# A change to a kernel

A Trainium2 kernel in raw Bass. Each change is traced through the code before it is run; then its result is given, and at the end why.

## The inputs

The reference program's inputs, by name, type and shape:

~~~text
x: float32 [8, 256, 128]
ctx_768: float32 [8, 256, 96]
L0_xattn_W_Q: float32 [128, 128]
L0_xattn_W_K: float32 [96, 128]
L0_xattn_W_V: float32 [96, 128]
L0_xattn_W_O: float32 [128, 128]
L0_xattn_ln_lat_g: float32 [128]
L0_xattn_ln_lat_b: float32 [128]
L0_xattn_ln_in_g: float32 [96]
L0_xattn_ln_in_b: float32 [96]
L0_ffn_W_r: float32 [128, 128]
L0_ffn_W_k: float32 [128, 128]
L0_ffn_W_v: float32 [128, 128]
L0_ffn_mu_r: float32 [128]
L0_ffn_mu_k: float32 [128]
L1_xattn_Wq: float32 [128, 128]
L1_xattn_bq: float32 [128]
L1_xattn_Wk: float32 [96, 128]
L1_xattn_bk: float32 [128]
L1_xattn_Wv: float32 [96, 128]
L1_xattn_bv: float32 [128]
L1_xattn_W1: float32 [128, 256]
L1_xattn_b1: float32 [256]
L1_xattn_W2: float32 [256, 128]
L1_xattn_b2: float32 [128]
L1_ffn_router_w: float32 [8, 128]
L1_ffn_w_gate: float32 [8, 256, 128]
L1_ffn_w_up: float32 [8, 256, 128]
L1_ffn_w_down: float32 [8, 128, 256]
L2_xattn_Wq: float32 [128, 128]
L2_xattn_bq: float32 [128]
L2_xattn_Wk: float32 [96, 128]
L2_xattn_bk: float32 [128]
L2_xattn_Wv: float32 [96, 128]
L2_xattn_bv: float32 [128]
L2_xattn_Wo: float32 [128, 128]
L2_xattn_bo: float32 [128]
L2_ffn_ln_g: float32 [128]
L2_ffn_ln_b: float32 [128]
L2_ffn_rW: float32 [128, 8]
L2_ffn_rb: float32 [8]
L2_ffn_W1: float32 [8, 128, 256]
L2_ffn_b1: float32 [8, 256]
L2_ffn_W2: float32 [8, 256, 128]
L2_ffn_b2: float32 [8, 128]
L3_xattn_ln1_g: float32 [128]
L3_xattn_ln1_b: float32 [128]
L3_xattn_ln2_g: float32 [96]
L3_xattn_ln2_b: float32 [96]
L3_xattn_Wq: float32 [128, 128]
L3_xattn_bq: float32 [128]
L3_xattn_Wk: float32 [96, 128]
L3_xattn_bk: float32 [128]
L3_xattn_Wv: float32 [96, 128]
L3_xattn_bv: float32 [128]
L3_xattn_Wo: float32 [128, 128]
L3_xattn_bo: float32 [128]
L3_ffn_gate_w: float32 [8, 128]
L3_ffn_w1: float32 [8, 128, 128]
L3_ffn_w2: float32 [8, 128, 128]
L3_ffn_w3: float32 [8, 128, 128]
L3_ffn_w1s: float32 [1, 128, 128]
L3_ffn_w2s: float32 [1, 128, 128]
L3_ffn_w3s: float32 [1, 128, 128]
~~~

## The kernel

This version passes the check below. Parts that the changes do not touch are left out, as marked.

~~~python
from contextlib import ExitStack
import math
import concourse.bass as bass
from concourse import mybir
import numpy as np
F32 = mybir.dt.float32
BF16 = mybir.dt.bfloat16
I32 = mybir.dt.int32
ALU = mybir.AluOpType
ACT = mybir.ActivationFunctionType
AX = mybir.AxisListType.X
P = 128
B = 8
T = 256
D = 128
C = 96
NT = B * T // P
EPS = 1e-5
NBLK = 4
BLK = B * T // NBLK
BT = BLK // P
# ... lines 22 to 30 left out
PACKS = {
# ... lines 32 to 41 left out
    "moe3": [("router", 8), ("w1", 9 * 128), ("w3", 9 * 128), ("w2", 9 * 128)],
# ... lines 43 to 48 left out
MOE = ("moe1", "moe2", "moe3")
SORTED = ("moe1", "moe2")
EXPERT = {"moe1": 768, "moe2": 512}
PARTS = 2
FIRST_PART = 4
PART = (range(0, 2 * FIRST_PART), range(2 * FIRST_PART, NT))
# ... lines 55 to 61 stand in the diff
TILES = (part_tiles(0), part_tiles(1))
ALL_TILES = sum(TILES)
AHEAD = 6
STORED_AFTER = 9
KEPT = 4
BACK = 16
SORT_STEPS = {
    "moe1": {"stats": ((-1, 3), (2, 3)), "rstd": ((-1, 4), (2, 4)), "norm": ((-1, 8), (2, 6)),
# ... lines 70 to 72 left out
    "moe2": {"stats": ((-2, 5), (-1, 5), (2, 5)), "rstd": ((-2, 7), (-1, 7), (2, 5)), "norm": ((-1, 0), (0, 0), (3, 5)),
# ... lines 74 to 76 left out
SEND_FROM = {"moe1": 12, "moe2": 7}
SEND_EVERY = {"moe1": 2, "moe2": 1}
ZERO_STEPS = range(-14, -2)
ZEROINGS = len(ZERO_STEPS) + 1
SORT_BEATS = {s: {"logits": -2, "top": -2, "pick": -2, "mark": -2, "rank": -1, "place": 0, "load": 3} for s in SORTED}
# ... lines 82 to 88 stand in the diff
TAKEN_OUT = -1e30
PIECES = {"moe1": 12, "moe2": 6}
SLOTS_TILE = 41
LOAD_STEPS = {"ctxt": -14, "moe1": -13, "att2": -1, "att3": 0}
# ... lines 93 to 115 left out
GROUPS = {"moe1": PART, "moe2": PART, "att3": tuple(range(t, t + BT) for t in range(0, NT, BT)),
# ... lines 117 to 222 left out
def build(nc, args, out):
    counts = Counts()
    done = counts.done
    with ExitStack() as ctx:
        def sb(name, shape, dt=F32):
            return ctx.enter_context(nc.sbuf_tensor(name, shape, dt))
        sem = {name: ctx.enter_context(nc.semaphore(name)) for name in EVENTS}
# ... lines 230 to 247 left out
        x_sb = sb("x_sb", [P, NT, D])
        ctx_sb = sb("ctx_sb", [P, NT, C])
        ctxt_sb = sb("ctxt_sb", [C, B * T])
# ... lines 251 to 255 left out
        def par(stage, name, rows=P):
            at = 0
            for n, w in PACKS[stage]:
                if n == name:
                    return pack[stage][0:rows, at:at + w]
                at += w
            raise KeyError(name)
# ... lines 263 to 267 left out
        stats = sb("stats", [P, NT, 6])
# ... lines 269 to 274 left out
        ct = sb("ct", [C, 2, T])
        qk = sb("qk", [P, 2, T])
        qk_rest = sb("qk_rest", [P, 2, T])
        qk_parts = sb("qk_parts", [P, 6, T], BF16)
# ... lines 279 to 285 stand in the diff
        exps = sb("exps", [P, RING, 2 * T])
        nd = sb("nd", [P, REGIONS, T])
        rden = sb("rden", [P, 2, 16])
        o = sb("o", [P, 2, D])
# ... lines 290 to 301 left out
        late = stack[0][:, :, :, :].rearrange("p h a t -> p (h a t)").bitcast(F32).rearrange("p (n t) -> p n t", t=BLK)
# ... lines 303 to 327 left out
        mix_w = {n: sb(f"mix_w{n}", [P, 2, P]) for n in ("wk", "wr")}
# ... lines 329 to 335 left out
        prob = exps[:, 2, :].rearrange("p (t k) -> p t k", t=2)
        pt = exps[:, 3, :]
        nbias = sb("nbias", [P, 2])
        den3 = sb("den3", [P, 2, 2])
        rden3 = sb("rden3", [P, 2, 2])
# ... lines 341 to 344 left out
        ps = ctx.enter_context(nc.psum_tensor("ps", [P, 8, 512], F32))
        TURN, SIDE = 4, 7
# ... lines 347 to 404 left out
        def mix_step(flow, g):
            return [b if flow == "att0" and valid(b) else None for b in (g - 4, g - 5, g - 6)]
        def logits_at(s, tiles):
            if s in SORTED:
                first = GROUPS[s][0 if tiles[0] in GROUPS[s][0] else 1][0]
                bank = TURN if s == "moe2" and first == 0 else SIDE
                return ps[:, bank, (tiles[0] - first) * E:(tiles[-1] + 1 - first) * E]
            bank = SIDE if tiles[0] in GROUPS[s][1] else 1 if s == "moe3" else 5
            return ps[:, bank, tiles[0] * E:(tiles[-1] + 1) * E]
        def turn_bank(s, i):
            return TURN_BANKS[s][i]
        def chunks_of(s):
            return CHUNKS[s] if s in SORTED else tuple(range(4 * i, 4 * i + 4) for i in range(4))
        def last_chunk(s, g):
# ... lines 419 to 424 stand in the diff
            return 2 * i + 1
        def wt_bank(s, i):
            return (2, 3, SIDE, SIDE)[i]
        def mix_at(what, heads):
# ... lines 429 to 432 left out
        def valid(b):
            return 0 <= b < B
        def wait(eng, name, stage, b, k=None):
            value = done(name, stage, b, k)
            if isinstance(value, int) and value <= 0:
                return
            eng.wait_ge(sem[name], value)
        def before(stage):
            names = [s for s in STAGES if s != "ffn0"]
            return names[names.index(stage) - 1] if names.index(stage) else None
        def after(stage):
            return STAGES[STAGES.index(stage) + 1]
        def wait_x(eng, stage):
            prev = before(stage)
            if prev:
                eng.wait_ge(sem["x_updated"], done("x_updated", prev, 99))
# ... lines 449 to 453 left out
        def ranks_at(s, g):
            n = len(GROUPS[s][g])
            bank, at = ((TURN if s == "moe2" else SIDE, P), (5, 0))[g]
# ... lines 457 to 498 left out
        def _(sp):
            xin = args["x"].rearrange("(n p) d -> p n d", p=P)
            cin = args["ctx"].rearrange("(n p) d -> p n d", p=P)
            sp.dma_start(x_sb[:, 0:2, :], xin[:, 0:2, :]).then_inc(loaded["x0"], 16)
# ... lines 503 to 505 left out
            sp.dma_start(x_sb[:, 2:, :], xin[:, 2:, :]).then_inc(loaded["x"], 16)
# ... lines 507 to 513 left out
            def load_at(g):
                if g == LOAD_STEPS["ctxt"]:
                    sp.dma_start(ctxt_sb[:, :], args["ctxt"]).then_inc(loaded["ctxt"], 16)
# ... lines 517 to 519 left out
            def load_tile(s, j):
                g, (i, landed) = part_of(j), ring(s, j, AHEAD)
                if j == PART_AT[g]:
                    for k in range(IN_FLIGHT):
                        sp.wait_ge(sent[k], sends_of(s, GROUPS[s][g][-1] + 1, k))
# ... lines 525 to 543 left out
            def store_output(s, j):
                i, landed = ring(s, j, KEPT)
                wait(sp, "y_ready", s, 0, j)
# ... lines 547 to 557 left out
            def spread_heads(s, p):
# ... lines 559 to 562 left out
                if (s, p) == EARLY:
                    wait(sp, "experts_ready", "moe1", 0)
# ... lines 565 to 575 left out
            for flow in FLOWS:
                if flow == "att2":
                    pass_tiles("moe1")
                for g, heads, (s, p), (sm, m), (sa, a), (sd, d), (sn, n) in steps_of(flow):
# ... lines 580 to 585 left out
                    if flow == "att2" and 1 <= p <= PIECES["moe2"]:
                        wait(sp, "y_psum", "moe1", 0)
# ... lines 588 to 594 left out
            pass_tiles("moe2")
            wait(sp, "y_psum", "moe2", 0)
            sp.dma_start(pack["moe3"][:, 0:cols["moe3"]], args["moe3"]).then_inc(loaded["moe3"], 16)
            def spread(first, last):
                at = slice(first * BLK, (last + 1) * BLK)
                wait(sp, "wt_ready", "moe3", 0, last)
# ... lines 601 to 603 left out
            def store(blk):
                wait(sp, "x_updated", "moe3", blk)
                sp.dma_start(out.rearrange("(n p) d -> p n d", p=P)[:, blk * BT:(blk + 1) * BT, :],
                             x_sb[:, blk * BT:(blk + 1) * BT, :]).then_inc(stored, 16)
# ... lines 608 to 623 left out
        def _(dve):
# ... lines 625 to 647 left out
                last.then_inc(sem["stats_taken"], 1)
# ... lines 649 to 665 left out
            def stats_all(s, g, tiles):
                if before(s) in SORTED:
                    wait(dve, "joined", before(s), 0, tiles[-1])
                elif tiles[-1] == NT - 1:
                    wait_x(dve, s)
                else:
                    wait(dve, "x_updated", before(s), tiles[-1] // 2)
                wait(dve, "rstd_ready", before(s), 99)
                for t in tiles:
                    last = dve.bn_stats(stats[:, t, :], x_sb[:, t, :])
                last.then_inc(sem["stats_taken"], 1)
                moments_all(s, g, tiles)
            def moments_all(s, g, tiles):
                wait(dve, "stats_taken", s, 0, g)
                for t in tiles:
                    last = dve.bn_aggr(moments[:, t, :], stats[:, t, :])
                last.then_inc(sem["moments_ready"], 1)
            def apply_all(s, g, tiles):
                wait(dve, "moments_ready", s, 0, g)
                wait(dve, "rstd_ready", s, 0, g)
                wait(dve, "zt_psum", before(s), 99)
                for t in tiles:
                    last = dve.tensor_scalar(z[:, t, :], x_sb[:, t, :], moments[:, t, 0:1], rstd[:, 0, t:t + 1],
                                             ALU.subtract, ALU.mult)
                    if t in [chunk[-1] for chunk in chunks_of(s)]:
                        last.then_inc(sem["z_ready"], 1)
# ... lines 692 to 700 left out
            def finish(s, d):
# ... lines 702 to 705 left out
                wait(dve, "ot_psum", s, d - 1)
                dve.tensor_tensor(o[:, :, :].rearrange("p t (h c) -> p t h c", h=nh), turned_view(s)[:, :, :, 0:dh],
                                  rden[:, :, 0:nh].unsqueeze(3).to_broadcast([P, 2, nh, dh]), ALU.mult)\
                    .then_inc(sem["o_ready"], 1)
            def residual(s, d):
                bias = s != "att0"
                wait(dve, "proj_psum", s, d)
                if bias:
                    wait(dve, "xb_ready", s, d)
                base = xb[:, :, :] if bias else x_sb[:, 2 * d:2 * d + 2, :]
                dve.tensor_tensor(x_sb[:, 2 * d:2 * d + 2, :],
                                  ps[:, ND, 2 * D:4 * D].rearrange("p (t c) -> p t c", t=2), base, ALU.add)\
                    .then_inc(sem["x_updated"], 1)
            def place_values(s, p):
                nh, dh = H[s], D // H[s]
                wait(dve, "v_psum", s, p)
# ... lines 722 to 737 left out
                last.then_inc(sem["v_ready"], 1)
            def beat(flow, step, u):
# ... lines 740 to 746 left out
                for st, b, h in due(flow, step, u, "m", row_beats):
# ... lines 748 to 751 left out
                    dve.tensor_reduce(negmax_of[b % 2][:, :, h:h + 1].rearrange("p t h -> p (t h)"),
                                      ps[:, h % 2, :].rearrange("p (t k) -> p t k", t=2),
                                      AX, ALU.max, negate=True).then_inc(sem["max_done"], 1)
                for st, b, _ in due(flow, step, u, "d", chain("finish")):
                    finish(st, b)
                if valid(p) and u == 1:
                    wait(dve, "qk_ready", s, p)
# ... lines 759 to 761 left out
                    dve.tensor_copy(qk_parts[:, 0:6:3, :], qk[:, :, :]).then_inc(sem["qk0_ready"], 1)
# ... lines 763 to 815 left out
            def mix_take_stats(f):
                s = "ffn0"
                wait(dve, "x_updated", "att0", f)
# ... lines 819 to 835 left out
            def scale_mix_weights():
                dve.wait_ge(loaded["ffn0"], 16)
                for n, mu in (("wk", "muk"), ("wr", "mur")):
# ... lines 839 to 841 left out
                for n in ("wk", "wr"):
                    last = dve.tensor_tensor(mix_w[n][:, 0, :], par("ffn0", n), mix_w[n][:, 1, :], ALU.subtract)
                last.then_inc(sem["mix_scaled"], 1)
            def single_head():
                s = "att3"
# ... lines 847 to 854 stand in the diff
                    dve.reciprocal(rden3[:, m % 2, :], den3[:, m % 2, :]).then_inc(sem["rden_ready"], 1)
                def average(d):
                    wait(dve, "rden_ready", s, d)
# ... lines 858 to 912 stand in the diff
                n = len(GROUPS[s][g])
                def chain(ins):
                    k = steps_taken.get(s, 0)
                    ins.then_inc(sem["route_steps"], 1)
# ... lines 917 to 922 left out
            def route_logits(s, g):
                chain, over, idx, lgg, rtg, rsg, wg = router_of(s, g)
                lp = logits_at(s, GROUPS[s][g]).rearrange("p (n e) -> p n e", e=E)
# ... lines 926 to 984 left out
            def place_tokens(s, g, part):
                chain, over, idx, e_all, rtg, rsg, wg = router_of(s, g)
                tiles, at = GROUPS[s][g], lists_of(s)
# ... lines 988 to 1022 left out
            def join_outputs(s, t):
                if t == GROUPS[s][1][0]:
                    take_shares(s, 1)
                if s == "moe2":
                    wait(dve, "x_plus", s, 0, 2 + t)
                for k in range(2):
                    n, landed = fetched(s, t, k)
                    dve.wait_ge(back_in[n], landed)
                    last = dve.scalar_tensor_tensor(out=x_sb[:, t, :], in0=back[:, n, :], scalar=share[:, k, t:t + 1],
                                                    in1=x_sb[:, t, :], op0=ALU.mult, op1=ALU.add)
                    if k == 0:
                        router_of(s, 0)[0](last)
                last.then_inc(sem["joined"], 1)
# ... lines 1036 to 1102 left out
                            dve.tensor_copy(y_kept[:, i, :], ps[:, 3 + j % 2, 0:D]).then_inc(sem["y_ready"], 1)
                        else:
                            b2 = par(s, "b2")[:, bass.ds(down_bias, D)]
                            dve.tensor_tensor(y_kept[:, i, :], ps[:, 3 + j % 2, 0:D], b2, ALU.add).then_inc(sem["y_ready"], 1)
# ... lines 1107 to 1152 left out
                        .then_inc(sem["x_updated"], 1)
# ... lines 1154 to 1163 left out
        def _(pool):
            def make_rstd_all(s, g, tiles):
                wait(pool, "moments_ready", s, 0, g)
                wait(pool, "z_ready", before(s), 99)
# ... lines 1168 to 1192 left out
            def add_bias(s, d):
                wait(pool, "mixed", "ffn0", 99) if s == "att1" and d == B - 1 else None
                wait(pool, "x_updated", s, d - 1)
                wait(pool, "joined", before(s), 0, 2 * d + 1) if before(s) in SORTED else None
                bo = par(s, "bo").unsqueeze(1).to_broadcast([P, 2, D])
                pool.tensor_tensor(xb[:, :, :], x_sb[:, 2 * d:2 * d + 2, :], bo, ALU.add).then_inc(sem["xb_ready"], 1)
# ... lines 1199 to 1327 left out
            for s in STAGES:
                if s in FLOWS:
                    attention(s)
                if s in ("ffn0", *ATT):
                    continue
                pool.wait_ge(loaded[s], whole(s))
                if s in SORTED:
                    sorted_tiles(s)
                    continue
                if s == "att3":
                    make_rstd_all(s, 1, GROUPS[s][1])
                    for t in range(2 * FETCHED_EARLY, NT):
                        for k in range(2):
                            fetch_output("moe2", t, k)
# ... lines 1342 to 1352 stand in the diff
                else:
                    make_rstd_all(s, 1, GROUPS[s][1])
        @block.scalar
        def _(act):
            act.wait_ge(const_ready, 2)
            def copy_turned(s, p):
# ... lines 1359 to 1361 left out
                if s == "att0":
                    wait(act, "v_psum", s, p - 1)
                    nc.scalar.activation(dst, ps[:, TURN, 0:T], ACT.Identity, bias=par(s, "xb"), scale=par(s, "xg"))
                    last = nc.scalar.activation(ct[:, 0, :], ps[0:C, TURN, T:2 * T], ACT.Identity, bias=par(s, "cb", C),
# ... lines 1366 to 1368 left out
                last.then_inc(sem["zt_ready"], 1)
            def copy_all(s, chunks=range(4)):
                if chunks[0] == 0:
                    act.wait_ge(loaded[s], whole(s))
                for i in chunks:
                    wait(act, "zt_psum", s, 0, turn_event(s, i))
                    wait(act, "qk_psum", before(s), 99) if s in MOE else None
                    chunk = chunks_of(s)[i]
                    dst = zt[:, chunk[0] // 2:chunk[-1] // 2 + 1, 1:1 + T]
                    src = ps[:, turn_bank(s, i), 0:len(chunk) * P].rearrange("p (b t) -> p b t", t=T)
                    if s in ("moe2", "att3"):
                        last = nc.scalar.activation(dst, src, ACT.Identity, bias=par(s, "xb"), scale=par(s, "xg"))
                    else:
                        last = nc.scalar.activation(dst, src, ACT.Copy)
                    last.then_inc(sem["zt_ready"], 1)
# ... lines 1384 to 1387 left out
            def fill_ones(i):
                ones = stack[i][MAXROW:MAXROW + 3, :, 1, :].bitcast(F32)
                half = neghalf[MAXROW:MAXROW + 3, 0, 0:1].unsqueeze(2).to_broadcast([3, 16, T // 2])
                nc.scalar.activation(ones, half, ACT.Copy, scale=-2.0 * TWO_ONES).then_inc(maxrow_ones, 1)
            def beat(flow, step, u):
# ... lines 1393 to 1405 left out
                if u == mix_at("turned", heads) and f2 is not None:
                    wait(act, "val_psum", "ffn0", f2)
                    wait(act, "gated", "ffn0", f2 - 1)
                    nc.scalar.activation(val, ps[:, TURN, T:2 * T], ACT.Copy, scale=0.5).then_inc(sem["val_ready"], 1)
# ... lines 1410 to 1428 left out
                for st, b, _ in due(flow, step, u, "d", chain("ot")):
                    wait(act, "ot_psum", st, b)
                    if st == "att1" and b > 0:
                        wait(act, "hid_psum", st, b - 1)
                    else:
                        wait(act, "proj_psum", st, b - 1)
                    nc.scalar.activation(ot[:, :], ps[:, ND, 0:T], ACT.Copy).then_inc(sem["ot_ready"], 1)
                for st, b, _ in due(flow, step, u, "d", chain("hid")):
                    if st == "att1":
                        wait(act, "hid_psum", st, b)
                        wait(act, "proj_psum", st, b - 1)
# ... lines 1440 to 1447 left out
                if u == 0 and valid(p):
                    wait(act, "qk_psum", s, p)
                    wait(act, "qkrest_ready", s, p - 1)
                    if s == "att0":
                        nc.scalar.activation(qk[:, :, :], ps[:, TURN, :].rearrange("p (a t) -> p a t", a=2),
                                             ACT.Copy).then_inc(sem["qk_ready"], 1)
                    else:
                        nc.scalar.activation(qk[:, 0, :], ps[:, qk_bank(s, p), 0:T], ACT.Identity, bias=par(s, "bq"))
                        nc.scalar.activation(qk[:, 1, :], ps[:, qk_bank(s, p), T:2 * T], ACT.Identity, bias=par(s, "bk"))\
                            .then_inc(sem["qk_ready"], 1)
# ... lines 1458 to 1483 left out
            def route_exp(s, g):
                ts = slice(GROUPS[s][g][0], GROUPS[s][g][-1] + 1)
                if s in SORTED:
                    wait(act, "picked", s, 0, g)
                    nc.scalar.activation(rs[3][:, ts], rs[1][:, ts], ACT.Exp).then_inc(sem["route_exp"], 1)
                    return
                wait(act, "route_exp_in", s, 0, g)
                nc.scalar.activation(lg[:, ts, :], rt[0][:, ts, :], ACT.Exp).then_inc(sem["route_exp"], 1)
# ... lines 1492 to 1495 left out
            def beside_first_block(s, e):
# ... lines 1497 to 1499 left out
                if e == 1:
                    copy_all(s, range(2, 4))
                if e == 3:
                    route_exp(s, 1)
                if e == 6:
                    copy_weights(s, 2)
                    copy_weights(s, 3)
# ... lines 1507 to 1514 stand in the diff
                s = "att3"
                scale = float(D) ** -0.5
                def copy_pt(d):
                    wait(act, "pt_psum", s, d)
                    wait(act, "pv_psum", s, d - 1)
# ... lines 1520 to 1562 stand in the diff
            def beside_last_tiles(e):
                first = EARLY[0]
                if e == 2:
                    act.wait_ge(loaded[first], 16)
# ... lines 1567 to 1571 left out
            def sorted_tiles(s):
                nc.scalar.activation(nbias[:, 0:1], neghalf[:, 0, 0:1], ACT.Silu if s == "moe1" else ACT.Gelu)
                copy_all(s, [len(CHUNKS[s]) - 1])
# ... lines 1575 to 1650 left out
        def _(pe):
            pe.wait_ge(const_ready, 5)
            def turn(s, p):
# ... lines 1654 to 1656 left out
                if s == "att0":
                    for t in range(2):
                        last = pe.transpose(ps[0:C, TURN, T + t * P:T + (t + 1) * P], ctx_sb[:, 2 * p + t, :], ident)
                last.then_inc(sem["zt_psum"], 1)
# ... lines 1661 to 1670 stand in the diff
            def logits(s, g, tiles=None):
                pe.wait_ge(loaded[s], whole(s))
                tiles = GROUPS[s][g] if tiles is None else tiles
                chunk = [i for i, c in enumerate(chunks_of(s)) if tiles[-1] in c][0]
                wait(pe, "zt_ready", s, 0, chunk)
                for t in tiles:
                    last = pe.matmul(logits_at(s, [t]), zt[:, t // 2, 1 + (t % 2) * P:1 + (t % 2 + 1) * P],
                                     par(s, "router"), start=True, stop=True)
                if tiles[-1] == GROUPS[s][g][-1]:
                    last.then_inc(sem["logits_psum"], 1)
# ... lines 1681 to 1698 left out
            def turn_o(s, d, bank):
                wait(pe, "o_ready", s, d)
                for t in range(2):
                    last = pe.transpose(ps[:, bank, t * P:(t + 1) * P], o[:, t, :], ident)
                last.then_inc(sem["ot_psum"], 1)
            def project_o(s, d, bank, at=0):
                wait(pe, "ot_ready", s, d)
                for t in range(2):
                    last = pe.matmul(ps[:, bank, at + t * D:at + (t + 1) * D], ot[:, t * P:(t + 1) * P], par(s, "wo"),
                                     start=True, stop=True)
                last.then_inc(sem["proj_psum"], 1)
# ... lines 1710 to 1728 left out
            def averages(s, a, j):
                nh, n = H[s], sub_heads(s)
                r, i = j // n, j % n
                if j == 0:
                    wait(pe, "v_ready", s, a)
# ... lines 1734 to 1745 left out
            def turn_max(s, m):
                wait(pe, "max_ready", s, m)
                wait(pe, "placed_ready", "moe1", 0, 0) if (s, m) == ("att1", B - 1) else None
                wait(pe, "route_exp_in", "moe1", 0, 0) if (s, m) == ("att1", B - 2) else None
# ... lines 1750 to 1754 left out
            def turn_averages(s, d):
                wait(pe, "nd_ready", s, d)
                wait(pe, "x_updated", s, d - 1) if d or before(s) not in SORTED else None
# ... lines 1758 to 1762 left out
            def beat(flow, step, u):
# ... lines 1764 to 1766 left out
                kv = ct[:, 0, :] if s == "att0" else ctxt_sb[:, p % B * T:(p % B + 1) * T]
# ... lines 1768 to 1771 left out
                if u == 0 and valid(p):
                    wait(pe, "zt_ready", s, p)
                    wait(pe, "hid_ready", sd, d - 1) if sd == "att1" and valid(d - 1) else None
# ... lines 1775 to 1781 left out
                if u == mix_at("turn", heads) and (f1 is not None or f2 is not None):
                    wait(pe, "qk_ready", s, p)
# ... lines 1784 to 1794 left out
                for st, b, _ in due(flow, step, u, "d", chain("proj")):
                    if st == "att1":
                        wait(pe, "zt_ready", sn, n)
                        wait(pe, "zt_ready", nxt, 0, 1) if b == B - 4 else None
                        wait(pe, "ot_ready", st, b)
# ... lines 1800 to 1805 left out
                if u == VALUE_BEAT and valid(p):
# ... lines 1807 to 1810 left out
                    last.then_inc(sem["v_psum"], 1)
                if u == mix_at("rk", heads) and f1 is not None:
                    wait(pe, "mix_scaled", "ffn0", 0)
                    wait(pe, "mix_zt_ready", "ffn0", f1)
                    wait(pe, "v_ready", s, p)
# ... lines 1816 to 1824 left out
                for st, b, _ in due(flow, step, u, "d", chain("proj2")):
                    if st == "att1":
# ... lines 1827 to 1831 left out
                        last.then_inc(sem["proj_psum"], 1)
                for st, b, _ in due(flow, step, u, "m", max_chain("turn")):
                    if u < VALUE_BEAT:
                        wait(pe, "v_ready", sm, m)
                        wait(pe, "gate_ready", "ffn0", f2) if f2 is not None else None
                    else:
                        wait(pe, "v_ready", s, p)
                        wait(pe, "gate_ready", "ffn0", f1) if f1 is not None else None
                    turn_max(st, b)
                if valid(n) and u == NORM_BEAT[heads] + 2 and (s, p) != EARLY:
                    wait(pe, "qk_ready", s, p)
# ... lines 1843 to 1845 left out
                if nxt in SORTED:
                    if (tail, u) in SORT_STEPS[nxt]["turn"]:
                        if tail <= 0:
                            wait(pe, "qk_ready", FLOWS[flow][-1], 99)
                            wait(pe, "hid_ready", "att1", B - 5) if nxt == "moe1" else None
# ... lines 1851 to 1853 left out
                    if sort_at(nxt, "logits", tail, u):
                        wait(pe, "v_ready", FLOWS[flow][-1], 99)
# ... lines 1856 to 1881 left out
            def turn_context(i):
                s = "att3"
                wait(pe, "zt_ready", s, 0, context_event(i - 1)) if i else None
                for t in range(4):
                    last = pe.transpose(ps[0:C, 7, t * P:(t + 1) * P], ctx_sb[:, 4 * i + t, :], ident)
                last.then_inc(sem["zt_psum"], 1)
            def single_head():
                s = "att3"
                def turn_probs(d):
                    wait(pe, "p_ready", s, d)
                    wait(pe, "pt_ready", s, d - 1)
                    for kt in range(2):
                        for t in range(2):
                            last = pe.transpose(ps[:, 3, kt * T + t * P:kt * T + (t + 1) * P],
                                                prob[:, t, kt * P:(kt + 1) * P], ident)
# ... lines 1897 to 1956 stand in the diff
                first = EARLY[0]
                if e == 2:
                    pe.wait_ge(loaded[first], 16)
                    turn(first, 0)
                for u in EARLY_BEATS[e]:
                    beat(first, next(steps_of(first)), u)
                if e == E - 1:
                    wait(pe, "qk_ready", first, 0)
                    turn(first, 1)
            def rank_tokens(s, g):
                n = len(GROUPS[s][g])
# ... lines 1968 to 1983 left out
            def sorted_tiles(s):
                turn_all(s, [len(CHUNKS[s]) - 1])
                for j in range(-2, ALL_TILES + 2):
# ... lines 1987 to 2002 left out
                    if 0 <= j - 1 < ALL_TILES:
                        pe.wait_ge(sem["ht_ready"], done("ht_ready", s, 0, j - 1))
                        pe.wait_ge(sem["y_ready"], done("y_ready", s, 0, j - 3)) if j >= 3 else None
# ... lines 2006 to 2021 left out
            def experts(s):
                for blk in range(NBLK):
                    for i in range(E + 2):
# ... lines 2025 to 2036 left out
                        if i >= 1:
# ... lines 2038 to 2040 left out
                            if q == 0:
                                wait_x(pe, s) if blk == 0 else None
                                wait(pe, "x_updated", s, blk - 2)
# ... lines 2044 to 2051 left out
            for s in STAGES:
# ... lines 2053 to 2055 left out
                if s == "att2":
                    wait(pe, "y_ready", before(s), 0)
# ... lines 2058 to 2087 left out
        one.update(bq=col(bq), bk=col(bk), bv=row(f[name + "bv"]))
# ... lines 2089 to 2120 left out
    both = {w: np.concatenate([f[n + w], f[n + w + "s"]]).transpose(1, 0, 2).reshape(P, -1) for w in ("w1", "w2", "w3")}
# ... lines 2122 to 2146 left out
~~~

## The check

Each version is built for the chip and then run in the instruction-level simulator with its race detector on. The run must end, and the outputs must be finite and agree with the reference within bounds. A version can fail by a data race, a semaphore race, a deadlock, NaN or inf, wrong values, a read of memory that it has not written, or a refusal by the build. The simulator fills memory that was never written with NaN and refuses most reads of bytes that still belong to an earlier tile. The race detector takes semaphore waits and drains, with what follows from them, as order. Queue order serves between TensorE's matmuls and transposes, except in the row-tile case below; on another engine it does not order a compute instruction's write after an earlier compute instruction's read, whatever the distance. It also counts as data races, when nothing orders them, two engines on one PSUM bank and 32-partition quadrant, reads included; two matmuls from different row tiles of one tiling mode into one bank and quadrant; and two Pool instructions in which different Q7 cores both read or both write the same 16 partitions, the cores being counted from each operand's start partition. A wait on an engine's compute instruction covers its earlier compute instructions. Most reads of SBUF or PSUM bytes last written under another tensor's name are refused, padding included.

## Change 1, to the kernel above

~~~diff
--- before.py
+++ after.py
@@ -55,7 +55,7 @@
 NORMED = {"moe1": (range(0, 8), range(8, 14), range(14, NT)), "moe2": (range(0, 6), range(6, 8), range(8, 14), range(14, NT))}
 CHUNKS = {"moe1": ((0, 1, 2, 3), (4, 5, 6, 7), (8, 9, 10, 11), (12, 13), (14, 15)),
           "moe2": ((0, 1, 2, 3), (4, 5), (6, 7), (8, 9, 10, 11), (12, 13), (14, 15))}
-TURN_BANKS = {"moe1": (4, 4, 0, 1, 5), "moe2": (4, 4, 4, 0, 1, 5), "att3": (6, 0, 0, 0), "moe3": (0, 1, 6, 7)}
+TURN_BANKS = {"moe1": (4, 4, 0, 1, 5), "moe2": (4, 4, 4, 0, 1, 5), "att3": (6, 6, 6, 6), "moe3": (6, 7, 6, 7)}
 def part_tiles(g):
     return E + (2 * P * len(PART[g]) - E) // P
 PART_AT = (0, part_tiles(0))
@@ -82,7 +82,8 @@
 EARLY_TILES = (33, 35, 36, 37, 39, 41, 43, 45)
 JOIN_TILES = {"moe1": (30, 32, 33, 35, 37, 39, 41, 43), "moe2": (30, 32, 34, 36, 39, 41, 43, 45)}
 PLUS_TILES = range(5, 5 + NT)
-JOIN_STEPS = {1: (8,), 2: (9, 10, 11), 3: (12,), 4: (13, 14, 15)}
+JOIN_STEPS = {3: (8,), 4: (9, 10, 11), 5: (12, 13), 6: (14, 15)}
+LATE_STEPS = {4: 2, 6: 3}
 LAST_TILES = {"stats": 37, "norm": 40, "turn": 41}
 FETCHED_EARLY = 4
 IN_FLIGHT = 3
@@ -279,7 +280,6 @@
         values = {n: sb(f"values{n}", [P, 3, 2, n, STRIP]) for n in (8, 16)}
         stack = [sb(f"stack{i}", [P, 16, 2, T], BF16) for i in range(3)]
         negmax_of = [sb(f"negmax{i}", [P, 2, 16]) for i in range(2)]
-        negmax = negmax_of[0]
         negmax_rest = sb("negmax_rest", [P, 2, 16])
         negmax_parts = sb("negmax_parts", [P, 2, 48], BF16)
         maxt = sb("maxt", [48, T], BF16)
@@ -419,6 +419,8 @@
             return [i for i, chunk in enumerate(chunks_of(s)) if chunk[-1] <= GROUPS[s][g][-1]][-1]
         def qk_bank(s, p):
             return 6 if s == EARLY[0] and p <= 1 else TURN
+        def scores_bank(p):
+            return 2 + 2 * (p % 2)
         def turn_event(s, i):
             return 2 * i if s == "att3" else i
         def context_event(i):
@@ -847,8 +849,9 @@
                 dve.wait_ge(loaded[s], whole(s))
                 def take_max(p):
                     wait(dve, "s_psum", s, p)
-                    dve.tensor_reduce(negmax[:, :, 0:1].rearrange("p t h -> p (t h)"),
-                                      ps[:, 2, :].rearrange("p (t k) -> p t k", t=2), AX, ALU.max, negate=True)\
+                    wait(dve, "nbias_ready", s, p - 2)
+                    dve.tensor_reduce(negmax_of[p % 2][:, :, 0:1].rearrange("p t h -> p (t h)"),
+                                      ps[:, scores_bank(p), :].rearrange("p (t k) -> p t k", t=2), AX, ALU.max, negate=True)\
                         .then_inc(sem["smax_ready"], 1)
                 def take_sum(m):
                     wait(dve, "p_ready", s, m)
@@ -858,55 +861,62 @@
                     wait(dve, "pv_psum", s, d)
                     wait(dve, "ot_psum", s, d - 1)
                     for t in range(2):
-                        last = dve.tensor_scalar(o[:, t, :], ps[:, 4, t * D:(t + 1) * D], rden3[:, d % 2, t:t + 1], None,
+                        last = dve.tensor_scalar(o[:, t, :], ps[:, 1, T + t * D:T + (t + 1) * D], rden3[:, d % 2, t:t + 1], None,
                                                  ALU.mult)
                     last.then_inc(sem["o_ready"], 1)
-                def add_output(d):
-                    wait(dve, "proj_psum", s, d)
-                    wait(dve, "xb_ready", s, d)
-                    dve.tensor_tensor(x_sb[:, 2 * d:2 * d + 2, :], ps[:, 6, 0:2 * D].rearrange("p (t c) -> p t c", t=2),
+                def add_output(n):
+                    wait(dve, "proj_psum", s, n)
+                    wait(dve, "xb_ready", s, n)
+                    dve.tensor_tensor(x_sb[:, 2 * n:2 * n + 2, :], ps[:, 5, 2 * D:4 * D].rearrange("p (t c) -> p t c", t=2),
                                       xb[:, :, :], ALU.add).then_inc(sem["x_updated"], 1)
-                for step in range(B):
-                    p, m, d = step, step - 1, step - 2
-                    if step == 0:
-                        apply_all(s, 1, GROUPS[s][1])
-                    if step in (3, 5):
-                        stats_all(s, step // 2 + 1, GROUPS[s][step // 2 + 1])
-                    if step >= 3 and 2 * (step - 3) in GROUPS["moe3"][0]:
-                        wait(dve, "x_updated", s, step - 3)
-                        for t in range(2 * (step - 3), 2 * (step - 3) + 2):
-                            last = dve.bn_stats(stats[:, t, :], x_sb[:, t, :])
-                        if step == 6:
-                            last.then_inc(sem["stats_taken"], 1)
-                    if step == 6:
-                        moments_all("moe3", 0, GROUPS["moe3"][0])
+                def keep_values(p):
                     wait(dve, "v_psum", s, p)
                     wait(dve, "pv_psum", s, p - 3)
                     bv = par(s, "bv").unsqueeze(1).to_broadcast([P, 2, D])
                     dve.tensor_tensor(v2[:, p % 3, :, :], ps[:, 1, 0:2 * D].rearrange("p (t c) -> p t c", t=2), bv,
                                       ALU.add).then_inc(sem["v_ready"], 1)
-                    if step in (6, 7):
-                        apply_all("moe3", 0, chunks_of("moe3")[step - 6])
+                def finish_older(step):
+                    d, n = step - 2, step - 3
+                    if valid(n):
+                        add_output(n)
                     if valid(d):
+                        take_sum(d)
                         average(d)
-                    if valid(m):
-                        take_sum(m)
-                    for t in JOIN_STEPS.get(step, ()):
-                        join_outputs("moe2", t)
-                    if step in (3, 5):
-                        apply_all(s, step // 2 + 1, GROUPS[s][step // 2 + 1])
-                    take_max(p)
-                    if valid(d):
-                        add_output(d)
-                average(B - 2)
+                def take_early_stats(b):
+                    wait(dve, "x_updated", s, b)
+                    for t in (2 * b, 2 * b + 1):
+                        last = dve.bn_stats(stats[:, t, :], x_sb[:, t, :])
+                    if t == GROUPS["moe3"][0][-1]:
+                        last.then_inc(sem["stats_taken"], 1)
+                        moments_all("moe3", 0, GROUPS["moe3"][0])
+                for step in range(B):
+                    if step == 0:
+                        apply_all(s, 1, GROUPS[s][1])
+                    if step in LATE_STEPS:
+                        finish_older(step)
+                        for t in JOIN_STEPS[step]:
+                            join_outputs("moe2", t)
+                        i = LATE_STEPS[step]
+                        stats_all(s, i, GROUPS[s][i])
+                        apply_all(s, i, GROUPS[s][i])
+                    keep_values(step)
+                    take_max(step)
+                    if step not in LATE_STEPS:
+                        finish_older(step)
+                        for t in JOIN_STEPS.get(step, ()):
+                            join_outputs("moe2", t)
+                    if step >= 3 and 2 * (step - 3) in GROUPS["moe3"][0]:
+                        take_early_stats(step - 3)
+                finish_older(B)
+                apply_all("moe3", 0, GROUPS["moe3"][0])
+                add_output(B - 2)
                 take_sum(B - 1)
                 route_logits("moe3", 0)
                 average(B - 1)
                 route_pick("moe3", 0, (0,))
-                add_output(B - 2)
+                add_output(B - 1)
                 route_pick("moe3", 0, (1,))
                 route_weights("moe3", 0)
-                add_output(B - 1)
             steps_taken = {}
             def router_of(s, g):
                 ts = slice(GROUPS[s][g][0], GROUPS[s][g][-1] + 1)
@@ -1342,11 +1352,12 @@
                         if t == 11:
                             add_bias(s, 0)
                         if t == 13:
+                            add_bias(s, 1)
                             make_rstd_all(s, 2, GROUPS[s][2])
-                            add_bias(s, 1)
                     add_bias(s, 2)
+                    add_bias(s, 3)
                     make_rstd_all(s, 3, GROUPS[s][3])
-                    for d in range(3, B):
+                    for d in range(4, B):
                         if d == 5:
                             make_rstd_all("moe3", 0, GROUPS["moe3"][0])
                         add_bias(s, d)
@@ -1507,8 +1518,7 @@
             def copy_context(i):
                 s = "att3"
                 wait(act, "zt_psum", s, 0, context_event(i))
-                wait(act, "v_psum", s, 2 * i - 1)
-                nc.scalar.activation(ct[:, :, :], ps[0:C, 7, :].rearrange("p (b t) -> p b t", b=2),
+                nc.scalar.activation(ctxt_sb[:, 2 * i * T:2 * (i + 1) * T], ps[0:C, 7, :],
                                      ACT.Identity, bias=par(s, "cb", C), scale=par(s, "cg", C))\
                     .then_inc(sem["zt_ready"], 1)
             def single_head():
@@ -1520,43 +1530,51 @@
                     nc.scalar.activation(pt[:, :], ps[:, 3, :], ACT.Copy).then_inc(sem["pt_ready"], 1)
                 def take_exp(m):
                     wait(act, "smax_ready", s, m)
-                    nc.scalar.activation(nbias[:, :], negmax[:, :, 0:1].rearrange("p t h -> p (t h)"), ACT.Copy,
+                    nc.scalar.activation(nbias[:, :], negmax_of[m % 2][:, :, 0:1].rearrange("p t h -> p (t h)"), ACT.Copy,
                                          scale=scale).then_inc(sem["nbias_ready"], 1)
                     wait(act, "nbias_ready", s, m)
                     wait(act, "pt_psum", s, m - 1)
                     for t in range(2):
-                        last = nc.scalar.activation(prob[:, t, :], ps[:, 2, t * T:(t + 1) * T], ACT.Exp,
+                        last = nc.scalar.activation(prob[:, t, :], ps[:, scores_bank(m), t * T:(t + 1) * T], ACT.Exp,
                                                     bias=nbias[:, t:t + 1], scale=scale,
                                                     accum_out=den3[:, m % 2, t:t + 1])
                     last.then_inc(sem["p_ready"], 1)
-                def copy_ot(d):
-                    wait(act, "ot_psum", s, d)
-                    wait(act, "proj_psum", s, d - 1)
+                def copy_ot(n):
+                    wait(act, "ot_psum", s, n)
+                    wait(act, "proj_psum", s, n - 1)
                     nc.scalar.activation(ot[:, :], ps[:, 5, 0:T], ACT.Copy).then_inc(sem["ot_ready"], 1)
-                for step in range(B):
-                    p, m, d = step, step - 1, step - 2
+                def copy_older(step):
+                    d, n = step - 2, step - 3
+                    if valid(n):
+                        copy_ot(n)
+                    if valid(d):
+                        copy_pt(d)
+                def copy_queries(p):
                     wait(act, "qk_psum", s, p)
                     wait(act, "s_psum", s, p - 1)
                     nc.scalar.activation(qk[:, 0, :], ps[:, 0, 0:T], ACT.Identity, bias=par(s, "bq"))
                     nc.scalar.activation(qk[:, 1, :], ps[:, 0, T:2 * T], ACT.Identity, bias=par(s, "bk"))\
                         .then_inc(sem["qk_ready"], 1)
-                    if p == 1:
-                        copy_all(s, [1])
-                        copy_context(1)
-                    if valid(d):
-                        copy_pt(d)
-                    if valid(m):
-                        take_exp(m)
-                    if valid(d):
-                        copy_ot(d)
-                    if p in (3, 5):
-                        copy_all(s, [p // 2 + 1])
-                        copy_context(p // 2 + 1)
-                copy_pt(B - 2)
+                def copy_chunk(i):
+                    copy_all(s, [i])
+                    copy_context(i)
+                for step in range(B):
+                    if step in LATE_STEPS:
+                        copy_older(step)
+                        take_exp(step - 1)
+                        copy_chunk(LATE_STEPS[step])
+                        copy_queries(step)
+                        continue
+                    copy_queries(step)
+                    copy_older(step)
+                    if step == 1:
+                        copy_chunk(1)
+                    if step:
+                        take_exp(step - 1)
+                copy_older(B)
                 take_exp(B - 1)
                 copy_all("moe3", range(2))
-                copy_pt(B - 1)
-                copy_ot(B - 2)
+                copy_older(B + 1)
                 route_exp("moe3", 0)
                 copy_ot(B - 1)
                 nc.scalar.activation(nbias[:, 0:1], neghalf[:, 0, 0:1], ACT.Silu)
@@ -1661,10 +1679,12 @@
             def turn_all(s, chunks=range(4)):
                 for i in chunks:
                     wait(pe, "z_ready", s, 0, i)
-                    if s == "moe3" and i < 2:
-                        wait(pe, "qk_ready" if i == 0 else "v_ready", before(s), 99)
+                    if s == "moe3":
+                        wait(pe, "zt_ready", before(s), 99) if i < 2 else wait(pe, "zt_ready", s, 0, i - 2)
                     if s in SORTED and i and turn_bank(s, i) == turn_bank(s, i - 1):
                         wait(pe, "zt_ready", s, 0, i - 1)
+                    if s == "att3" and i:
+                        wait(pe, "zt_ready", s, 0, turn_event(s, i - 1))
                     for k, t in enumerate(chunks_of(s)[i]):
                         last = pe.transpose(ps[:, turn_bank(s, i), k * P:(k + 1) * P], z[:, t, :], ident)
                     last.then_inc(sem["zt_psum"], 1)
@@ -1897,60 +1917,73 @@
                     last.then_inc(sem["pt_psum"], 1)
                 def average(d):
                     wait(pe, "pt_ready", s, d)
-                    wait(pe, "v_ready", s, d)
+                    wait(pe, "v_ready", s, d + 1 if d + 2 in LATE_STEPS else d + 2)
                     wait(pe, "o_ready", s, d - 1)
-                    wait(pe, "y_ready", "moe2", 0) if d == 0 else None
                     for t in range(2):
                         for kt in range(2):
-                            last = pe.matmul(ps[:, 4, t * D:(t + 1) * D], pt[:, kt * T + t * P:kt * T + (t + 1) * P],
+                            last = pe.matmul(ps[:, 1, T + t * D:T + (t + 1) * D], pt[:, kt * T + t * P:kt * T + (t + 1) * P],
                                              v2[:, d % 3, kt, :], start=(kt == 0), stop=(kt == 1))
                     last.then_inc(sem["pv_psum"], 1)
-                def turn_average(d):
-                    wait(pe, "ot_ready", s, d - 1)
-                    turn_o(s, d, 5)
-                def project(d):
-                    wait(pe, "x_updated", s, d - 1)
-                    project_o(s, d, 6)
-                for step in range(B):
-                    p, d = step, step - 2
+                def turn_average(n):
+                    wait(pe, "x_updated", s, n - 1)
+                    turn_o(s, n, 5)
+                def project(n):
+                    project_o(s, n, 5, 2 * D)
+                def queries_and_keys(p):
                     wait(pe, "zt_ready", s, 0, context_event(p // 2))
                     wait(pe, "qk_ready", s, p - 1)
+                    kv = ctxt_sb[:, p * T:(p + 1) * T]
                     pe.matmul(ps[:, 0, 0:T], par(s, "wq"), zt[:, p, 1:1 + T], start=True, stop=True)
-                    pe.matmul(ps[:, 0, T:2 * T], par(s, "wk", C), ct[:, p % 2, :], start=True, stop=True)\
+                    pe.matmul(ps[:, 0, T:2 * T], par(s, "wk", C), kv, start=True, stop=True)\
                         .then_inc(sem["qk_psum"], 1)
+                def find_values(p):
+                    wait(pe, "v_ready", s, p - 1)
+                    wait(pe, "o_ready", s, p - 2 if p in LATE_STEPS else p - 3)
+                    for t in range(2):
+                        last = pe.matmul(ps[:, 1, t * D:(t + 1) * D], ctxt_sb[:, p * T + t * P:p * T + (t + 1) * P],
+                                         par(s, "wv", C), start=True, stop=True)
+                    last.then_inc(sem["v_psum"], 1)
+                def score(p):
+                    wait(pe, "qk_ready", s, p)
+                    wait(pe, "p_ready", s, p - 2)
+                    wait(pe, "y_ready", "moe2", 0) if p == 1 else None
+                    for t in range(2):
+                        last = pe.matmul(ps[:, scores_bank(p), t * T:(t + 1) * T], qk[:, 0, t * P:(t + 1) * P], qk[:, 1, :],
+                                         start=True, stop=True)
+                    last.then_inc(sem["s_psum"], 1)
+                for step in range(B):
+                    p, d, n = step, step - 2, step - 3
+                    late = step in LATE_STEPS
+                    if not late:
+                        queries_and_keys(p)
+                    if valid(n):
+                        turn_average(n)
                     if valid(d):
                         turn_probs(d)
-                    wait(pe, "v_ready", s, p - 1)
-                    for t in range(2):
-                        last = pe.matmul(ps[:, 1, t * D:(t + 1) * D], ct[:, p % 2, t * P:(t + 1) * P],
-                                         par(s, "wv", C), start=True, stop=True)
-                    last.then_inc(sem["v_psum"], 1)
+                    if late:
+                        project(n) if valid(n) else None
+                        average(d)
+                        turn_all(s, [LATE_STEPS[step]])
+                        turn_context(LATE_STEPS[step])
+                        queries_and_keys(p)
+                    find_values(p)
+                    score(p)
                     if p == 1:
-                        wait(pe, "qk_ready", s, p)
                         turn_all(s, [1])
                         turn_context(1)
-                    if valid(d):
-                        average(d)
-                    wait(pe, "qk_ready", s, p)
-                    wait(pe, "p_ready", s, p - 1)
-                    for t in range(2):
-                        last = pe.matmul(ps[:, 2, t * T:(t + 1) * T], qk[:, 0, t * P:(t + 1) * P], qk[:, 1, :],
-                                         start=True, stop=True)
-                    last.then_inc(sem["s_psum"], 1)
-                    if valid(d):
-                        turn_average(d)
-                        project(d)
-                    if p in (3, 5):
-                        turn_all(s, [p // 2 + 1])
-                        turn_context(p // 2 + 1)
+                    if not late:
+                        project(n) if valid(n) else None
+                        average(d) if valid(d) else None
+                turn_average(B - 3)
                 turn_probs(B - 2)
+                project(B - 3)
+                average(B - 2)
                 turn_all("moe3", range(2))
-                average(B - 2)
+                turn_average(B - 2)
                 turn_probs(B - 1)
-                turn_average(B - 2)
+                project(B - 2)
                 logits("moe3", 0)
                 average(B - 1)
-                project(B - 2)
                 turn_average(B - 1)
                 project(B - 1)
             def beside_last_tiles(e):
~~~

### Trace

1. The diff, in order:
 - `TURN_BANKS`: att3 uses bank 6 throughout; moe3 uses 6, 7, 6, 7.
 - `JOIN_STEPS`, `LATE_STEPS = {4: 2, 6: 3}`: moe2 joins move, and steps 4 and 6 get their own order.
 - `negmax` is dropped; `negmax_of[p % 2]` replaces it. `scores_bank(p)` gives bank 2 or 4.
 - DVE: `take_max`, `average` (now bank 1, columns 256:512), `add_output` (bank 5, columns 256:512), and the step loop and tail.
 - Pool: `add_bias(1)` moves before rstd 2, `add_bias(3)` before rstd 3.
 - ACT: context goes to `ctxt_sb` instead of `ct`; the step loop is reordered.
 - PE: waits in `turn_all`; averages in bank 1; turned averages and projection in bank 5; the loop and tail are reordered.

2. Operands. `ctxt_sb` is `[C, B * T]`; context chunk i writes columns 512i to 512i+511, and values read `p * T + t * P`, so for p = 7 the last column is 2047. That is in bounds, and chunk p//2 is awaited through `context_event(p // 2)`. The destination and `ps[0:C, 7, :]` both hold 512 columns. PSUM access is by PE, ACT and DVE only, and averages take exactly 256 columns. Where `turn_context(0)` is called is left out.

3. Could the two score banks be overwritten early? `score(p)` waits `p_ready` p-2, the last reader of that bank, and p_ready(p-2) follows `smax_ready`. Bank 4's first use, p = 1, waits `y_ready` of moe2. The max slot p % 2 is guarded by `wait(dve, "nbias_ready", s, p - 2)`. Both rings hold.

4. Is `den3[:, m % 2, :]` rewritten before `take_sum(m-2)` reads it? On ordinary steps `take_sum(m-2)` follows `take_max(m)`, so `smax_ready` does not cover it. ACT, however, runs `copy_older(m+1)` before `take_exp(m)`: `copy_ot(m-2)` waits `ot_psum`, whose transpose waits `o_ready` m-2, which follows `rden_ready` and the sum. Even m = 7 goes through `copy_older(B)`, that is `copy_ot(5)`. Closed.

5. Deadlock at a late step? At step 4 PE runs turn_average(1), turn_probs(2) (p_ready 2 came in ACT step 3), project(1), and average(2), which waits `v_ready` 3 by the LATE_STEPS branch. DVE runs add_output(1), take_sum(2), average(2), joins 9 to 11, then stats and apply of tiles 8 to 11. Pool has `add_bias(1)` before rstd 2, so add_output(1) is fed. ACT runs copy_ot(1), copy_pt(2), take_exp(3), then chunk 2. PE then transposes chunk 2 and starts queries(4). At step 6 add_output(3) needs xb 3; `add_bias(3)` waits x_updated 2, given at DVE step 5, and precedes rstd 3. No cycle appears.

6. Bank 1 in the loop. `find_values(p)` writes 0:256 and `average(d)` writes 256:512; DVE reads both. On an ordinary step 3, values(3) wait v_ready 2 and o_ready 0; average(1) then waits v_ready 3 and o_ready 0. At step 4 average(2) waits v_ready 3 and o_ready 1, and values(4) wait o_ready 2. Each PE write of the bank therefore follows the preceding DVE read. At step 5 values wait o_ready 2, the last average at that point. The loop is safe.

7. Bank 5. `turn_average(n)` waits x_updated n-1, so DVE has left the upper half, and `project(n)` waits ot_ready n, so ACT has left the lower half. `add_output(n)` follows proj_psum. This alternation closes.

8. Tail, banks 6 and 7. `turn_all("moe3", range(2))` waits every att3 `zt_ready`, so the ACT reads of 6 and 7 are over. `z_ready` comes from DVE's apply after `finish_older(B)`, which needs only average(6) and projection 5, both earlier on PE. No stall.

9. Tail, bank 1. Who else uses it? `logits_at` is unchanged: for moe3's first group, `bank = SIDE if tiles[0] in GROUPS[s][1] else 1 if s == "moe3" else 5`. That group is tiles 0 to 7 (the former code took its stats in steps 3 to 6), so `logits("moe3", 0)` writes bank 1 from column 0. Before the change att3's average was in bank 4; now it is in bank 1.
 - The logits writes themselves follow `turn_average(6)`, which waits o_ready 6, so they do not meet the DVE read of average 6.
 - The next PE item is `average(B - 1)`, writing `ps[:, 1, T + t * D:...]`. DVE's `route_logits("moe3", 0)` takes `lp = logits_at(...)` from bank 1, and DVE runs it before its own `average(B - 1)`.

10. Does any wait of PE's average(7) cover the logits read? It waits `pt_ready` 7, `v_ready` through the last block, and `o_ready` 6.
 - o_ready 6 is incremented in `finish_older(B)`, before `route_logits`.
 - pt_ready 7 comes from ACT's `copy_older(B + 1)`: copy_ot(6) waits ot_psum 6 and proj_psum 5; copy_pt(7) waits pt_psum 7 and pv_psum 6. All are PE events issued before the logits. `route_exp`, which does depend on DVE's routing, stands after it on ACT.
 - v_ready 7 is older still.
 - `project(B - 2)` waits ot_ready 6, which again does not depend on the logits read.
 So nothing orders the read of bank 1, columns 0 onward, against the matmul into columns 256:512. Disjoint columns do not help: the Trainium skill's PSUM page says a TensorE write and a VectorE read of one bank and quadrant collide, whichever bytes they touch. All 128 partitions are involved on both sides. The instructions inside `route_logits` that use `lp` are left out, but `lp` is logits in PSUM, which DVE must read there.

11. Weighing. The rings, den3, bank 5 and the late steps close by named waits. The tail's average(7) against the logits read has none, and the race detector judges order, not timing, so it does not depend on a lucky schedule. No earlier deadlock or uninitialized read was found. The forecast is a PSUM bank conflict on bank 1, counted as a data race.

Verdict before the run: it fails with a data race (chance of passing: 8 in 100).

### Result

The version failed with a data race.

~~~text
PsumBankConflict: PSUM bank conflict (core 0): DVE READ(ps) and the earlier PE WRITE(ps) both use PSUM bank 1, partitions 0-31, and nothing orders them: the earlier instruction is PE instruction #2888 and engine DVE is only synchronized with PE instructions through #2884.
Prior Instruction I-15628 :  PE Matmult out=[dt.float32@ps_set+896:[[4096, 128], [1, 128]]] in=[dt.float32@exps_set+384:[[4096, 128], [1, 128]], dt.float32@exps_set+1920:[[4096, 128], [1, 128]]] start_tensor_calc=False stop_tensor_calc=True tile_size=(128, 128) tile_position=(0, 0)  update:S[pv_psum]++1
Current Instruction I-4079 : DVE TensorCopy wait:S[logits_psum]>=5 out=[dt.float32@lg_set:[[128, 128], [1, 64]]] in=[dt.float32@ps_set+512:[[4096, 128], [1, 64]]]  update:S[route_steps]++1
~~~

## Trying a fix

Steps 9 and 10 found it: PE's write at `ps_set+896` is bank 1, column 384, `average(B - 1)` with t = 1; DVE's read at `ps_set+512` is the 64 logits. A repair must separate banks or order them; bank 0 is idle after `qk_ready` 7.

~~~diff
--- before.py
+++ after.py
@@ -410,5 +410,5 @@
                 bank = TURN if s == "moe2" and first == 0 else SIDE
                 return ps[:, bank, (tiles[0] - first) * E:(tiles[-1] + 1 - first) * E]
-            bank = SIDE if tiles[0] in GROUPS[s][1] else 1 if s == "moe3" else 5
+            bank = SIDE if tiles[0] in GROUPS[s][1] else 0 if s == "moe3" else 5
             return ps[:, bank, tiles[0] * E:(tiles[-1] + 1) * E]
         def turn_bank(s, i):
~~~

The logits follow `score(7)`, whose `qk_ready` 7 wait covers ACT's last read of bank 0. Later bank 0 writes follow `turn_average(7)`, whose `o_ready` 7 wait covers `route_logits`. No wait is added, so no new cycle. The remaining risk is a hidden fault in the left-out experts, likely on bank 5, where `add_output(7)` now reads late. Chance of passing: 77 in 100.

The patched version passed the check.

The run confirms that the new bank clears the race and that no second fault shows, bank 5 included; the patched version was not run on a chip. The patch cures the fault, adds no wait and keeps the whole change. That bank 0 "is idle" is shown by printed lines only for the tail: the experts' banks are left out, and the forecast's worry about them was a guess. No other printed place needs mending.

## Why change 1 failed

The deciding rule, in the message and the Trainium skill's PSUM page, is that two engines on one bank and quadrant need an order, even at disjoint columns. In the starting kernel the average lay in bank 4, so `average(B - 1)` could run beside the logits read of bank 1. By that page, two such accesses at the same time on a chip raise `PSUM_COLLISION`, and the reads mostly return wrong data (not run).

The trace in hindsight. The trace's forecast was right, by the real cause: steps 9 and 10 named the pair and the missing wait.

Step 8 is false in "needs only average(6) and projection 5". `finish_older(B)` also runs `take_sum(6)`, which waits `p_ready` 6 from ACT, and `add_output(5)` waits `xb_ready` 5 from Pool; the apply then waits `rstd_ready`. Its finding of no stall stands.

Step 10 rested on unprinted lines of `route_logits`, as it said; the message settles that read as a DVE TensorCopy from bank 1. Step 10's `v_ready` "through the last block" rests on how `done` treats block 9, which is left out.

The patched version's run supports the traced orders for scores, den3, bank 5 and the late steps in the simulator.

To carry over. When a PSUM result moves to another bank, list every other use of that bank, including helpers such as `logits_at` that the diff leaves alone. For each two uses of it by different engines in one 32-partition quadrant, reads included, find an order through the waits, direct or by way of other engines, even at disjoint columns.
